# A change to a kernel

A Trainium2 kernel in raw Bass. Each change is traced through the code before it is run; then its result is given, and at the end why.

## The inputs

From the reference program:

~~~python
kernel_name = 'mk_decoder_postln_d1_seqx_r8_9a57c4'
~~~

The reference program's inputs, by name, type and shape:

~~~text
x: float32 [2, 256, 512]
ctx_4096: float32 [2, 512, 512]
L0_attn_ln_w: float32 [512]
L0_attn_ln_b: float32 [512]
L0_attn_Wq: float32 [512, 512]
L0_attn_Wk: float32 [128, 512]
L0_attn_Wv: float32 [128, 512]
L0_attn_Wo: float32 [512, 512]
L0_xattn_x1_scale: float32 [1]
L0_xattn_x1_zp: float32 [1]
L0_xattn_x2_scale: float32 [1]
L0_xattn_x2_zp: float32 [1]
L0_ffn_gate_qweight: int32 [64, 1376]
L0_ffn_gate_scales: float32 [4, 1376]
L0_ffn_gate_qzeros: int32 [4, 172]
L0_ffn_gate_g_idx: int32 [512]
L0_ffn_up_qweight: int32 [64, 1376]
L0_ffn_up_scales: float32 [4, 1376]
L0_ffn_up_qzeros: int32 [4, 172]
L0_ffn_up_g_idx: int32 [512]
L0_ffn_down_qweight: int32 [172, 512]
L0_ffn_down_scales: float32 [10, 512]
L0_ffn_down_qzeros: int32 [10, 64]
L0_ffn_down_g_idx: int32 [1376]
~~~

## The kernel

This version passes the check below. Parts that the changes do not touch are left out, as marked.

~~~python
from contextlib import ExitStack
import concourse.bass as bass
from concourse import mybir
F32, BF16, FP16, I32 = mybir.dt.float32, mybir.dt.bfloat16, mybir.dt.float16, mybir.dt.int32
ALU, ACT, AX = mybir.AluOpType, mybir.ActivationFunctionType, mybir.AxisListType
P = 128
B, S, D = 2, 256, 512
TILES = B * S // P
TPB = S // P
DC = D // P
HEADS, KV, DH = 32, 8, 16
REP = HEADS // KV
QKC = (HEADS + KV) * DH // P
WQ, WK, WV = 0, HEADS * DH, (HEADS + KV) * DH
WALL = (HEADS + 2 * KV) * DH
HALF = P // 2
QKW = P + HALF
SET = 8
SETS = HEADS // SET
PAIRS = SET // 2
KROWS = 4 * DH + 2
INTER = 1376
FC = -(-INTER // P)
GU, GD = D // P, INTER // P
MAGIC = 12582912.0
QB = 127.0
LN_EPS = 1e-5
ACT_MIN = 1e-5
PIECES = [(0, 512), (512, 512), (1024, INTER - 1024)]
def fwidth(j):
    return min(P, INTER - j * P)
def down_rows(j):
    if j < 8:
        return j, 8
    if j < 10:
        return 1024 + (j - 8), 2
    return 1280, 1
def gather_units():
    return [("gu", (m, c, p)) for p in range(len(PIECES)) for m in (1, 0) for c in range(DC)] + \
           [("down", j) for j in range(FC)]
def post_steps(b):
    return [(k, b) for k in ("attn_max", "attn_round", "attn_T", "attn_proj", "attn_ln", "ln_round", "ln_T",
                             "ctx_mm", "ctx_ln", "x2_T")]
SLOTS = B * SETS * PAIRS
MAX_LEAD = 8
SPLIT_END_AT = 4
CTX_REST_AT = 12
GU_SLOTS = 16
POST_FIRST, POST_END = 2, 8
DOWN_FIRST = 4
FFN_FIRST, FFN_EARLY = 8, 8
FILL = (1, 1, 0, 2, 1, 1, 1, 1, 1, 2)
DOWN_EARLY = 1
DOWN_CUTS = [(0, 4), (4, 8), (8, FC)]
def spread(steps, first, last):
    return [(first + n * (last - first) // len(steps), step) for n, step in enumerate(steps)]
def make_plan():
    ctx = [("ctx_op", (b, part, k)) for b in range(B) for part in range(2) for k in range(4)]
    plan = [("const", 0), ("wsum", 0), ("ln1_stats", 0), ("ln1", 0), ("xqT", 0), ("xqT", 1), ("ln1_stats", 1),
            ("wscale", 0), ("ln1", 1)] + ctx[:3] + [("xqT", 2)] + ctx[3:4] + [("xqT", 3)] + ctx[4:10] + \
# ... lines 61 to 74 left out
    def max_steps(first, last):
        out = []
        for kind, (s, q, pair) in maxima[first:last]:
            out.append((kind, (s, q, pair)))
            if (q, pair) == (0, 0) and s >= 1:
                out.append(("maxT", s - 1))
            if pair == PAIRS - 1:
                out.append(("max_end", (s, q)))
        if first < len(maxima) <= last:
            out.append(("maxT", B * SETS - 1))
        return out
    extra = {z: [] for z in range(SLOTS + 1)}
    gather = gather_units()
    gu, down = gather[:6 * 4], gather[6 * 4:]
# ... lines 89 to 92 left out
    ffn = [("ffn", (0, j)) for j in range(FC)]
    for z, step in spread(ffn[:FFN_EARLY], half + FFN_FIRST, SLOTS):
        extra[z].append(step)
    ffn = ffn[FFN_EARLY:]
# ... lines 97 to 114 left out
            plan += ms[:1] + st + e[:1] + ms[1:] + values + e[1:]
        if z in (8, 9):
            plan += [("ctx_sum", z - 8)]
    plan += [("pv", SLOTS // 2 - 1), ("norm", B * SETS - 1)]
    post = post_steps(1)
    fill = ffn[:]
    for u in range(TPB):
# ... lines 122 to 130 left out
    return split_units(plan)
def split_units(plan):
    out, late = [], []
    for step in plan:
# ... lines 135 to 146 left out
def decoder_layer(nc, x, ctx, wT, woT, ln_w, ln_b, qscal, gidx, sc_all, zq_all, qg, qu, qd, cst, shifts, out):
    plan = make_plan()
    with ExitStack() as stack:
        def sb(name, shape, dt):
            return stack.enter_context(nc.sbuf_tensor(name, shape, dt))
        def sem(name):
            return stack.enter_context(nc.semaphore(name))
# ... lines 154 to 157 left out
        region_a = sb("region_a", [P, FC * 2 * S], F32)
        w_raw = region_a[:, 0:DC * WALL].rearrange("p (c n) -> p c n", c=DC)
        wo_raw = region_a[:, DC * WALL:DC * (WALL + D)].rearrange("p (c n) -> p c n", c=DC)
        s_f32 = region_a[:, 0:INTER]
        s_rest = region_a[:, INTER:2 * INTER]
        s_part = region_a[:, 2 * INTER:2 * INTER + INTER // 2].bitcast(BF16)
        hT = region_a[:, 0:FC * S].rearrange("p (j t) -> p j t", j=FC)
        tern = sb("tern", [P, DC * (QKC * QKW + P)], BF16)
        w_qk = tern[:, 0:DC * QKC * QKW].rearrange("p (k n) -> p k n", n=QKW)
        w_v = tern[:, DC * QKC * QKW:DC * (QKC * QKW + P)].rearrange("p (c n) -> p c n", c=DC)
# ... lines 168 to 171 left out
        w_f32 = region_a[:, FC * 2 * S - 2 * D - 128:FC * 2 * S - 128].rearrange("p (a n) -> p a n", a=2)
        w_down = [region_a[:, FC * S + j * D:FC * S + (j + 1) * D] for j in range(DOWN_EARLY)] + \
# ... lines 174 to 200 left out
        ident = sb("ident", [P, P], F32)
# ... lines 202 to 208 left out
        small = sb("small", [P, 64], F32)
# ... lines 210 to 218 left out
        gate_act = trig
        rowcode = probs_flat[:, 2 * D:2 * D + 3 * P].rearrange("p (m r) -> p m r", m=3)
        zq = probs_flat[:, 2 * D + 3 * P:2 * D + 3 * P + INTER // 8].bitcast(I32)
        ones = probs_flat[:, 2 * D - P:2 * D]
        diag = probs_flat[:, 0:TILES * P].rearrange("p (u t) -> p u t", u=TILES)
        w_abs = probs_flat[:, DC * D:2 * DC * D].rearrange("p (c n) -> p c n", c=DC)
        def w_halves(m, c, piece):
            n0, nn = PIECES[piece]
            both = w_gu[:, m, c, n0:n0 + nn].bitcast(FP16)
            return both[:, 0:nn], both[:, nn:2 * nn]
        def tmp16(u):
            return tmp[:, u, 0, 0:D // 2].bitcast(BF16)
        magic = small[:, 0:1]
        half_neg = small[:, 1:2]
# ... lines 233 to 240 left out
        off1, off2, ss = small[:, 26:27], small[:, 27:28], small[:, 28:29]
        ss_off1, ss_off2, ss_off12 = small[:, 29:30], small[:, 30:31], small[:, 31:32]
        r_term = small[:, 32:36]
        s_max, s_top = small[:, 41:42], small[:, 42:43]
        s_bits = small[:, 43:46].bitcast(I32)
        power = small[:, 46:48]
        row_power, gate_half, gate_up_half = small[:, 48:49], small[:, 49:50], small[:, 50:51]
        is_gu = small[:, 52:54]
        st_bank = stack.enter_context(nc.psum_tensor("st_bank", [P, 4, 512], F32))
        dve_bank = [stack.enter_context(nc.psum_tensor(f"dve_bank{i}", [P, 512], F32)) for i in range(2)]
        pv_bank = stack.enter_context(nc.psum_tensor("pv_bank", [P, 512], F32))
        act_bank = stack.enter_context(nc.psum_tensor("act_bank", [P, 512], F32))
# ... lines 253 to 259 left out
        bank_full, bank_free = sem("bank_full"), sem("bank_free")
# ... lines 261 to 276 left out
        high_w, low_w = sem("high_w"), sem("low_w")
        smax_ready, power_ready, x2_halved, x2_split = sem("smax_ready"), sem("power_ready"), sem("x2_halved"), sem("x2_split")
        s_powered = sem("s_powered")
        onehotT_ready, srows_ready = sem("onehotT_ready"), sem("srows_ready")
        x1_ready, x1_scaled, x1_rounded, x1_cast = sem("x1_ready"), sem("x1_scaled"), sem("x1_rounded"), sem("x1_cast")
        x2_ready = sem("x2_ready")
        tanh_ready, h_ready = sem("tanh_ready"), sem("h_ready")
        turned_ready, high_ready = sem("turned_ready"), sem("high_ready")
        s_split, s_rest_ready = sem("s_split"), sem("s_rest_ready")
        z_ints_ready, z_ready = sem("z_ints_ready"), sem("z_ready")
        unpacked, nib_ready = sem("unpacked"), sem("nib_ready")
# ... lines 288 to 290 left out
        scratch = nc.dram_tensor("qk_scratch", [B, QKC, 2, P, S], FP16, kind="Internal").ap()
        units = gather_units()
        qk_steps = [i for kind, i in plan if kind == "qk"]
        st_items, n = {}, 0
        for kind, i in plan:
# ... lines 296 to 299 left out
        for kind, i in plan:
# ... lines 301 to 307 left out
        def wait_taken(eng, item):
            eng.wait_ge(pair_free[item % 2], item // 2 + 1)
        def wait_exp(eng, n, part):
            wait_taken(eng, st_items["st", (n, part)])
# ... lines 312 to 314 left out
        for kind, i in plan:
# ... lines 316 to 319 left out
        def unit_size(unit):
            kind, i = unit
            return (P, PIECES[i[2]][1]) if kind == "gu" else (fwidth(i), D)
        class Ring:
            def __init__(self, slots):
                self.n, self.slots = 0, slots
            def fill(self, eng, free):
                if self.n >= self.slots:
                    eng.wait_ge(free, self.n - self.slots + 1)
                self.n += 1
                return (self.n - 1) % self.slots
            def take(self, eng, full):
                self.n += 1
                eng.wait_ge(full, self.n)
                return (self.n - 1) % self.slots
        class Pairs:
            def __init__(self):
                self.n = 0
            def fill(self, pe):
                if self.n >= 2:
                    pe.wait_ge(pair_free[self.n % 2], self.n // 2)
                self.n += 1
                return (self.n - 1) % 2
            def take(self, eng=None):
                self.n += 1
                if eng is not None:
                    eng.wait_ge(pair_full, self.n)
                return (self.n - 1) % 2
# ... lines 348 to 410 left out
        def _(pe):
            ring, aring, pairs = Ring(2), Ring(1), Pairs()
            rows = [0]
            def transpose_rows(k, t=None):
                if t is None:
                    rows[0] += 1
                    pe.wait_ge(rowq_ready, rows[0])
                else:
                    pe.wait_ge(x1_cast, t + 1)
                aring.fill(pe, abank_done)
                dst = act_bank[:, 0:D // 2].bitcast(BF16)
                src = tmp16(k)
                for c in range(DC):
                    last = pe.transpose(dst[:, c * P:(c + 1) * P], src[:, c * P:(c + 1) * P], ident16[:, :])
                last.then_inc(abank_full, 1)
            for kind, i in plan:
# ... lines 427 to 457 left out
                if kind == "scale_power" and i == 1:
                    pe.wait_ge(smax_ready, 1)
                    k = ring.fill(pe, bank_free)
                    pe.matmul(dve_bank[k][0:1, 0:2 * GU], s_max[0:2 * GU, :], ident[0:2 * GU, 0:2 * GU],
                              start=True, stop=True).then_inc(bank_full, 1)
                if kind == "scale_power" and i == 2:
                    pe.wait_ge(smax_ready, 2)
                    k = ring.fill(pe, bank_free)
                    pe.matmul(dve_bank[k][:, 0:2], ones[0:1, :], s_bits[0:1, 1:3].bitcast(F32),
                              start=True, stop=True).then_inc(bank_full, 1)
                if kind == "ctx_sum":
                    pe.wait_ge(ctx_ready, 2 * (i + 1))
# ... lines 470 to 482 left out
                if kind == "max":
                    s, q, pair = i
                    b, h0 = s // SETS, SET * (s % SETS)
                    if q == 0 and pair == 0 and s % SETS < 2:
                        pe.wait_ge(stack_ready[b][s % SETS], 16 * (8 if s % SETS == 0 else 4))
                    k = ring.fill(pe, bank_free)
                    for e in range(2):
# ... lines 490 to 596 left out
                if kind == "ffn":
# ... lines 598 to 600 left out
                    if j % 4 == 0:
                        pe.wait_ge(low_w, 2 * DC * (j // 4 + 1))
                    if j == 0:
                        pe.wait_ge(x2_split, TPB * (b + 1))
# ... lines 605 to 615 left out
                if kind == "down_mm":
                    b, u, cut = i
                    j0, j1 = DOWN_CUTS[cut]
                    if u == 0:
                        pe.wait_ge(h_ready, FC * b + j1)
                        if b == 0:
                            for j in range(j0, j1):
                                wait_taken(pe, st_items["down", j])
                    if cut == 0 and b == 0:
                        if u == 0:
                            pe.wait_ge(oT_ready, B * SETS)
                        else:
                            pe.wait_ge(down_free, u)
                    if cut == 0 and b > 0:
                        down_k = ring.fill(pe, bank_free)
                    bank = dve_bank[down_k] if b > 0 else pv_bank
                    for j in range(j0, j1):
                        w = fwidth(j)
                        last = pe.matmul(bank[:, :], hT[0:w, j, u * P:(u + 1) * P], w_down[j][0:w, :],
                                         start=(j == 0), stop=(j == FC - 1))
                    if j1 == FC:
                        last.then_inc(bank_full if b > 0 else down_full, 1)
        @block.scalar
        def _(act):
            aring, pairs = Ring(1), Pairs()
            rows_scaled = [0]
            def scale_rows(src):
                for u in range(TPB):
                    rows_scaled[0] += 1
                    act.wait_ge(norm_ready, rows_scaled[0])
                    act.activation(tmp[:, u, 1, :], src(u), ACT.Copy, scale=amax[:, u, 2:3]).then_inc(scaled_ready, 1)
            def evacuate_rows(t):
                aring.take(act, abank_full)
                act.activation(rowT[:, :, t * P:(t + 1) * P],
                               act_bank[:, 0:D // 2].bitcast(BF16).rearrange("p (c t) -> p c t", c=DC),
                               ACT.Copy).then_inc(abank_done, 1)
            def cast(n):
                kk, nn = unit_size(units[n])
                act.wait_ge(unpacked, n + 1)
                if n >= 2:
                    wait_taken(act, st_items[units[n - 2]])
                act.activation(nib16[0:kk, n % 2, 0:nn], nibbles[0:kk, n % 2, 0:nn], ACT.Copy).then_inc(nib_ready, 1)
            for j in range(SET):
                act.dma_start(trig[j::SET, :, :].rearrange("d a t -> d (a t)"), cst[0:DH, P:P + 2 * S]).then_inc(in_trig, 16)
            for kind, i in plan:
                if kind == "wsum":
# ... lines 662 to 668 left out
                if kind == "wscale":
# ... lines 670 to 674 left out
                    act.activation(turned[:, :, QKC - 1, :, :], raw[:, :, QKC - 1, :, :], ACT.Copy, scale=wscale[:, 1:2])
                    act.activation(w_raw[:, :, WV:WALL], w_raw[:, :, WV:WALL], ACT.Copy, scale=wscale[:, 2:3]).then_inc(w_scaled, 1)
                    act.activation(wo_raw, wo_raw, ACT.Copy, scale=wscale[:, 3:4]).then_inc(w_scaled, 1)
                if kind == "xqT":
                    evacuate_rows(i)
                if kind == "qk":
                    b, c = i
                    n = qk_steps.index(i)
                    act.wait_ge(turned_ready, n + 1)
                    act.activation(qk_halves[b][:, c, 0, :], tmp[:, n % 2, 1, 0:S], ACT.Copy).then_inc(high_ready, 1)
                if kind == "v":
                    aring.take(act, abank_full)
# ... lines 687 to 706 left out
                if kind == "onehots":
                    n0, n1 = 8 * i, min(19, 8 * i + 8)
                    aring.take(act, abank_full)
                    act.activation(onehot[:, n0:n1, :],
                                   act_bank[:, :].bitcast(BF16).rearrange("p (k r) -> p k r", r=P)[:, 0:n1 - n0, :],
                                   ACT.Copy).then_inc(abank_done, 1)
                if kind == "split":
                    act.wait_ge(in_sc, 32)
                    act.wait_ge(power_ready, 1)
                    act.activation(s_f32[0:96, :], s_f32[0:96, :], ACT.Copy, scale=row_power[0:96, :]).then_inc(s_powered, 1)
                    act.wait_ge(s_powered, 1)
                    act.activation(s_rows[0:32, :], s_f32[0:32, :], ACT.Copy).then_inc(s_split, 1)
                    act.activation(s_part[0:96, :], s_f32[0:96, :], ACT.Copy).then_inc(s_split, 1)
                if kind == "split_end":
                    act.wait_ge(s_rest_ready, 1)
                    act.activation(s_rows[32:64, :], s_rest[32:64, :], ACT.Copy).then_inc(s_split, 1)
                    act.activation(s_part[64:96, :], s_rest[64:96, :], ACT.Copy).then_inc(s_split, 1)
                    cast(0)
                if kind == "pre":
# ... lines 726 to 728 left out
                    if n >= 2:
                        wait_taken(act, st_items[units[n - 2]])
                    act.activation(nib16[0:kk, n % 2, 0:nn], st_bank[0:kk, 2 * a, 0:nn], ACT.Copy).then_inc(centred_ready, 1)
                    if n + 1 < len(units):
                        cast(n + 1)
                    if n >= 1 and units[n - 1][0] == "gu":
                        wait_taken(act, st_items[units[n - 1]])
                        act.activation(w_halves(*units[n - 1][1])[0], w_f32[:, (n - 1) % 2, 0:unit_size(units[n - 1])[1]],
                                       ACT.Copy).then_inc(high_w, 1)
                if kind == "maxT":
                    s = i
                    aring.take(act, abank_full)
                    if s >= 2:
                        act.wait_ge(m_stacked[s % 2], 32 * (s // 2))
                    act.activation(maxT[:, s % 2, :], act_bank[0:2 * SET, 0:S // 2].bitcast(FP16), ACT.Copy).then_inc(abank_done, 1)
                if kind == "st":
                    n, part = i
# ... lines 746 to 751 left out
                if kind == "pv" and i % TPB == TPB - 1:
                    s = i // TPB
                    act.wait_ge(probs_used, i + 1)
                    if s >= 2:
                        act.wait_ge(attn_ready, s - 1)
                    act.activation(oT[:, s % 2, :], pv_bank[:, :], ACT.Copy).then_inc(oT_ready, 1)
                if kind == "attn_max":
                    scale_rows(lambda u: attn[:, u, :])
# ... lines 760 to 774 left out
                if kind == "x2_T":
                    for u in range(TPB):
                        t = TPB * i + u
                        aring.take(act, abank_full)
                        act.activation(tmp[:, u, 0, :], act_bank[:, :], ACT.Copy).then_inc(abank_done, 1)
                    for u in range(TPB):
                        t = TPB * i + u
                        act.wait_ge(abank_done, taken["x2_T", i, u])
                        act.activation(x2_high[:, :, t * P:(t + 1) * P], tmp[:, u, 0, :].rearrange("p (c t) -> p c t", c=DC),
                                       ACT.Copy).then_inc(x2_halved, 1)
                if kind == "ffn":
                    b, j = i
                    n = b * FC + j
                    w = fwidth(j)
                    act.wait_ge(bank_full, ffn_items[i] + 1)
                    if n >= 2:
                        act.wait_ge(h_ready, n - 1)
                    act.activation(gate_act[0:w, n % 2, :], dve_bank[ffn_items[i] % 2][0:w, 0:S], ACT.Tanh,
                                   scale=gate_half[0:w, :]).then_inc(tanh_ready, 1)
        @block.gpsimd
        def _(pool):
            n = 0
            steps = [0]
            def done(ins):
                steps[0] += 1
                ins.then_inc(pool_step, 1)
                pool.wait_ge(pool_step, steps[0])
            done(pool.memset(v_rows[:, :, :, :], 0.0))
            pool.memset(v_rows[:, :, :, DH:DH + 1], 1.0).then_inc(v_cleared, 1)
            pool.wait_ge(v_cleared, 1)
            pool.memset(qk_stack[4 * DH:KROWS, :, HEADS:, :], -1.0).then_inc(rows_cleared, 1)
            pool.wait_ge(rows_cleared, 1)
            pool.wait_ge(const_ready, 1)
            for kind, i in plan:
                if kind in ("ln1_stats", "attn_proj", "ctx_mm", "down_out"):
                    for t in [TPB * i[0] + i[1]] if kind == "down_out" else range(TPB * i, TPB * i + TPB):
                        n += 1
                        pool.wait_ge(var_ready, n)
                        pool.tensor_tensor(rstd[:, t:t + 1], mv[:, t, 2:3], half_neg, ALU.pow).then_inc(rstd_ready, 1)
                        pool.wait_ge(rstd_ready, n)
                if kind == "pre" and units.index(i) >= 1 and units[units.index(i) - 1][0] == "gu":
                    k = units.index(i) - 1
                    high, low = w_halves(*units[k][1])
                    pool.wait_ge(high_w, k + 1)
                    pool.tensor_tensor(low, w_f32[:, k % 2, 0:unit_size(units[k])[1]], high, ALU.subtract).then_inc(low_w, 1)
                    pool.wait_ge(low_w, k + 1)
                if kind == "indices":
                    pool.wait_ge(in_s, 80)
                    f = gixf
                    done(pool.tensor_copy(f[:, 0, :], gix[:, :]))
                    gu_cols, d_cols = slice(0, 2 * DC), slice(2 * DC, 19)
                    for cols, g in ((gu_cols, GU), (d_cols, GD)):
                        done(pool.tensor_scalar(f[:, 1, cols], f[:, 0, cols], 0.0, float(g), ALU.is_lt, ALU.mult))
                    done(pool.tensor_tensor(f[:, 2, :], f[:, 0, :], f[:, 1, :], ALU.add))
                    for cols, g in ((gu_cols, GU), (d_cols, GD)):
                        done(pool.tensor_scalar(f[:, 0, cols], f[:, 2, cols], 0.0, float(g - 1), ALU.max, ALU.min))
                    for k in range(19):
                        done(pool.tensor_scalar(onehotT[:, k, :], rowcode[:, 0 if k < DC else 1 if k < 2 * DC else 2, :],
                                                f[:, 0, k:k + 1], None, ALU.is_equal))
                    pool.sem_inc(onehotT_ready, 1)
                    done(pool.memset(s_rows[96:P, :].bitcast(F32), 0.0))
                    done(pool.memset(z_rows[0:96, :].bitcast(F32), 0.0))
                if kind == "split":
                    pool.wait_ge(s_split, 2)
                    pool.tensor_tensor(s_rest[0:96, :], s_f32[0:96, :], s_part[0:96, :], ALU.subtract).then_inc(s_rest_ready, 1)
                    pool.wait_ge(s_rest_ready, 1)
                if kind == "ints":
                    pool.wait_ge(z_ints_ready, 1)
                    z = z_int[96:P, :, :]
                    for dst, src in ((z_rows[96:P, 0:1024].rearrange("p (v i) -> p v i", v=8), z[:, :, 0:128]),
                                     (z_rows[96:P, 1024:1280].rearrange("p (c i r) -> p r c i", c=2, r=4),
                                      z[:, :, 128:160].rearrange("p (r c) i -> p r c i", c=2)),
                                     (z_rows[96:P, 1280:INTER].rearrange("p (i v) -> p v i", v=8), z[:, :, 160:172])):
                        done(pool.tensor_scalar(dst, src, -1.0, -1.0, ALU.mult, ALU.add))
                    pool.sem_inc(z_ready, 1)
                if kind == "split_end":
                    pool.wait_ge(s_split, 4)
                    pool.tensor_tensor(s_rows[64:96, :], s_rest[64:96, :], s_part[64:96, :], ALU.subtract).then_inc(srows_ready, 1)
                    pool.wait_ge(srows_ready, 1)
        @block.vector
        def _(dve):
            ring = Ring(2)
            steps, lns, scaled = [0], [0], [0]
            def link(*instructions):
                for ins in instructions:
                    steps[0] += 1
                    ins.then_inc(dve_step, 1)
                dve.wait_ge(dve_step, steps[0])
            def statistics(tiles):
                link(*[dve.bn_stats(stats[:, t, 0:6], state[:, t, :]) for t in tiles])
                link(*[dve.bn_aggr(mv[:, t, 0:2], stats[:, t, 0:6]) for t in tiles])
                for t in tiles:
                    dve.tensor_scalar(mv[:, t, 2:3], mv[:, t, 1:2], LN_EPS, None, ALU.add).then_inc(var_ready, 1)
                lns[0] += len(tiles)
            def normalise(tiles):
                dve.wait_ge(rstd_ready, lns[0])
                link(*[dve.tensor_scalar(state[:, t, :], state[:, t, :], mv[:, t, 0:1], rstd[:, t:t + 1],
                                         ALU.subtract, ALU.mult) for t in tiles])
# ... lines 873 to 886 left out
            def quantise_rows(tiles, src):
                link(*[dve.tensor_reduce(amax[:, u, 0:1], src(u), AX.X, ALU.max, apply_absolute_value=True) for u in range(TPB)])
                link(*[dve.tensor_scalar(row_s[:, t, 0:1], amax[:, u, 0:1], ACT_MIN, 1.0 / QB, ALU.max, ALU.mult)
                       for u, t in enumerate(tiles)])
            for kind, i in plan:
# ... lines 892 to 961 left out
                if kind in ("qk", "qk_end"):
# ... lines 963 to 971 left out
                    if n >= 1:
                        b, c = qk_steps[n - 1]
                        dve.wait_ge(high_ready, n)
                        dve.tensor_tensor(qk_halves[b][:, c, 1, :], tmp[:, (n - 1) % 2, 1, 0:S], qk_halves[b][:, c, 0, :],
                                          ALU.subtract).then_inc(halves_ready, 1)
                    if kind == "qk":
                        dve.wait_ge(bank_free, ring.n)
                        if n >= 2:
                            dve.wait_ge(halves_ready, n - 1)
                        dve.tensor_tensor(tmp[:, n % 2, 1, 0:S], rot[:, 0:S], rot[:, S:2 * S], ALU.add).then_inc(turned_ready, 1)
                if kind == "scale_power" and i == 0:
                    dve.wait_ge(in_sc, 32)
                    dve.tensor_reduce(s_max[0:2 * GU, :], s_f32[0:2 * GU, :], AX.X, ALU.max,
                                      apply_absolute_value=True).then_inc(smax_ready, 1)
                if kind == "scale_power" and i == 1:
                    k = ring.take(dve, bank_full)
                    dve.tensor_reduce(s_top[0:1, :], dve_bank[k][0:1, 0:2 * GU], AX.X, ALU.max).then_inc(bank_free, 1)
                    dve.wait_ge(bank_free, ring.n)
                    link(dve.tensor_scalar(s_top[0:1, :], s_top[0:1, :], 2.0 ** -50, None, ALU.max))
                    link(dve.tensor_scalar(s_bits[0:1, 0:1], s_top[0:1, :].bitcast(I32), 23, None, ALU.logical_shift_right))
                    link(dve.tensor_scalar(s_bits[0:1, 1:2], s_bits[0:1, 0:1], -1, 262, ALU.mult, ALU.add),
                         dve.tensor_scalar(s_bits[0:1, 2:3], s_bits[0:1, 0:1], -8, None, ALU.add))
                    dve.tensor_scalar(s_bits[0:1, 1:3], s_bits[0:1, 1:3], 23, None, ALU.logical_shift_left).then_inc(smax_ready, 1)
                if kind == "scale_power" and i == 2:
                    k = ring.take(dve, bank_full)
                    dve.tensor_copy(power, dve_bank[k][:, 0:2]).then_inc(bank_free, 1)
                    dve.wait_ge(bank_free, ring.n)
                    dve.scalar_tensor_tensor(out=row_power, in0=is_gu[:, 0:1], scalar=power[:, 0:1], in1=is_gu[:, 1:2],
                                             op0=ALU.mult, op1=ALU.add).then_inc(power_ready, 1)
                    link(dve.tensor_scalar(gate_half, power[:, 1:2], 0.5, None, ALU.mult))
                    link(dve.tensor_tensor(gate_up_half, gate_half, power[:, 1:2], ALU.mult))
                if kind == "ctx_sum":
                    b = i
                    if b == 0:
                        dve.wait_ge(halves_ready, len(qk_steps))
                    k = ring.take(dve, bank_full)
                    dve.tensor_scalar(corr[:, b, :], dve_bank[k][:, :], ss_off1, ss_off12, ALU.mult, ALU.add).then_inc(bank_free, 1)
                if kind == "ints":
                    dve.wait_ge(in_sc, 32)
# ... lines 1011 to 1021 left out
                if kind == "max":
                    s, q, pair = i
                    k = ring.take(dve, bank_full)
                    dve.tensor_reduce(mrow[:, q, 0, 2 * pair:2 * pair + 2],
                                      dve_bank[k][:, :].rearrange("p (e k) -> p e k", e=2), AX.X, ALU.max).then_inc(bank_free, 1)
                if kind == "max_end":
                    s, q = i
# ... lines 1029 to 1031 left out
                    link(dve.tensor_tensor(mhalf[:, q, 0, :], mrow[:, q, 0, :], mrow[:, q, 0, :], ALU.max))
                    dve.tensor_tensor(mhalf[:, q, 1, :], mrow[:, q, 0, :], mhalf[:, q, 0, :], ALU.subtract).then_inc(m_ready, 1)
                    dve.wait_ge(m_ready, TPB * s + q + 1)
                if kind in ("gu", "down"):
                    n = units.index((kind, i))
                    kk, nn = unit_size(units[n])
                    if i == (0, 0, 0):
                        dve.wait_ge(ctx_ready, 2 * B)
                    dst = w_f32[:, n % 2, 0:nn] if kind == "gu" else w_down[i][0:kk, :]
                    if kind == "down" and i == DOWN_EARLY:
                        wait_exp(dve, SLOTS // 2 // B - 1, 0)
                        wait_exp(dve, SLOTS // 2 // B - 1, 1)
                    item = st_items[kind, i]
                    a = item % 2
                    dve.wait_ge(centred_ready, n + 1)
                    if kind == "gu" and n >= 2:
                        dve.wait_ge(low_w, n - 1)
                    dve.tensor_tensor(dst, nib16[0:kk, n % 2, 0:nn], st_bank[0:kk, 2 * a + 1, 0:nn],
                                      ALU.mult).then_inc(pair_free[a], 1)
# ... lines 1051 to 1095 left out
                if kind == "ctx_mm":
# ... lines 1097 to 1101 left out
                    for t in tiles:
                        k = ring.take(dve, bank_full)
                        dve.scalar_tensor_tensor(out=state[:, t, :], in0=dve_bank[k][:, :], scalar=ss, in1=state[:, t, :],
                                                 op0=ALU.mult, op1=ALU.add).then_inc(bank_free, 1)
                    dve.wait_ge(bank_free, ring.n)
                    statistics(tiles)
# ... lines 1108 to 1111 left out
                if kind == "x2_T":
                    for u in range(TPB):
                        t = TPB * i + u
                        dve.wait_ge(x2_halved, t + 1)
                        dve.tensor_tensor(x2_low[:, :, t * P:(t + 1) * P], tmp[:, u, 0, :].rearrange("p (c t) -> p c t", c=DC),
                                          x2_high[:, :, t * P:(t + 1) * P], ALU.subtract).then_inc(x2_split, 1)
                if kind == "ffn":
                    b, j = i
# ... lines 1120 to 1122 left out
                    dve.wait_ge(tanh_ready, n + 1)
                    g = gate_act[0:w, n % 2, :]
                    link(dve.scalar_tensor_tensor(out=g, in0=g, scalar=1.0, in1=dve_bank[k][0:w, 0:S], op0=ALU.add, op1=ALU.mult))
                    link(dve.scalar_tensor_tensor(out=hT[0:w, j, :], in0=g, scalar=gate_up_half[0:w, :], in1=dve_bank[k][0:w, S:2 * S],
                                                  op0=ALU.mult, op1=ALU.mult))
                    dve.sem_inc(h_ready, 1)
                    dve.sem_inc(bank_free, 1)
                if kind == "down_out":
# ... lines 1131 to 1135 left out
                    else:
                        src, freed = dve_bank[ring.take(dve, bank_full)], bank_free
                    row = state[:, t, :].rearrange("p (i v) -> p v i", v=8)
                    dve.tensor_tensor(row, row, src[:, :].rearrange("p (v i) -> p v i", v=8), ALU.add).then_inc(freed, 1)
                    dve.wait_ge(freed, u + 1 if b == 0 else ring.n)
                    statistics([t])
                    normalise([t])
                    dve.sem_inc(out_ready, 1)
def kernel(**inputs):
# ... lines 1145 to 1148 left out
    def pack(m):
        return np.ascontiguousarray(m.reshape(-1, P, m.shape[1]).transpose(1, 0, 2))
# ... lines 1151 to 1178 left out
        row = part % 32 - r0
# ... lines 1180 to 1206 left out
    args = [nc.dram_tensor(n, v.shape, mybir.dt.from_np(v.dtype), kind="ExternalInput").ap() for n, v in arrays.items()]
    out = nc.dram_tensor("out", (B, S, D), F32, kind="ExternalOutput").ap()
# ... lines 1209 to 1212 left out
~~~

## The check

Each version is built for the chip and then run in the instruction-level simulator with its race detector on. The run must end, and the outputs must be finite and agree with the reference within bounds. A version can fail by a data race, a semaphore race, a deadlock, NaN or inf, wrong values, a read of memory that it has not written, or a refusal by the build. The simulator fills memory that was never written with NaN and refuses most reads of bytes that still belong to an earlier tile.

## Change 1, to the kernel above

~~~diff
--- before.py
+++ after.py
@@ -23,6 +23,7 @@
 FC = -(-INTER // P)
 GU, GD = D // P, INTER // P
 MAGIC = 12582912.0
+H_DOWN, H_UP = 2.0 ** -29, 2.0 ** 29
 QB = 127.0
 LN_EPS = 1e-5
 ACT_MIN = 1e-5
@@ -115,7 +116,7 @@
             plan += ms[:1] + st + e[:1] + ms[1:] + values + e[1:]
         if z in (8, 9):
             plan += [("ctx_sum", z - 8)]
-    plan += [("pv", SLOTS // 2 - 1), ("norm", B * SETS - 1)]
+    plan += [("pv", SLOTS // 2 - 1), ("norm", B * SETS - 1), ("last_high", 0)]
     post = post_steps(1)
     fill = ffn[:]
     for u in range(TPB):
@@ -161,7 +162,8 @@
         s_f32 = region_a[:, 0:INTER]
         s_rest = region_a[:, INTER:2 * INTER]
         s_part = region_a[:, 2 * INTER:2 * INTER + INTER // 2].bitcast(BF16)
-        hT = region_a[:, 0:FC * S].rearrange("p (j t) -> p j t", j=FC)
+        h_high, h_low = (region_a[:, n * FC * S // 2:(n + 1) * FC * S // 2].bitcast(FP16).rearrange("p (j t) -> p j t", j=FC)
+                         for n in range(2))
         tern = sb("tern", [P, DC * (QKC * QKW + P)], BF16)
         w_qk = tern[:, 0:DC * QKC * QKW].rearrange("p (k n) -> p k n", n=QKW)
         w_v = tern[:, DC * QKC * QKW:DC * (QKC * QKW + P)].rearrange("p (c n) -> p c n", c=DC)
@@ -226,6 +228,11 @@
             n0, nn = PIECES[piece]
             both = w_gu[:, m, c, n0:n0 + nn].bitcast(FP16)
             return both[:, 0:nn], both[:, nn:2 * nn]
+        def down_halves(j):
+            both = w_down[j][0:fwidth(j), :].bitcast(FP16)
+            return both[:, 0:D], both[:, D:2 * D]
+        def unit_halves(unit):
+            return w_halves(*unit[1]) if unit[0] == "gu" else down_halves(unit[1])
         def tmp16(u):
             return tmp[:, u, 0, 0:D // 2].bitcast(BF16)
         magic = small[:, 0:1]
@@ -241,10 +248,11 @@
         off1, off2, ss = small[:, 26:27], small[:, 27:28], small[:, 28:29]
         ss_off1, ss_off2, ss_off12 = small[:, 29:30], small[:, 30:31], small[:, 31:32]
         r_term = small[:, 32:36]
-        s_max, s_top = small[:, 41:42], small[:, 42:43]
-        s_bits = small[:, 43:46].bitcast(I32)
-        power = small[:, 46:48]
-        row_power, gate_half, gate_up_half = small[:, 48:49], small[:, 49:50], small[:, 50:51]
+        s_max, s_top = small[:, 41:42], small[:, 42:44]
+        s_bits = small[:, 44:50].bitcast(I32)
+        power = small[:, 54:58]
+        row_power, gate_half, out_scale = small[:, 58:59], small[:, 59:60], small[:, 60:61]
+        down_power = small[:, 61:62]
         is_gu = small[:, 52:54]
         st_bank = stack.enter_context(nc.psum_tensor("st_bank", [P, 4, 512], F32))
         dve_bank = [stack.enter_context(nc.psum_tensor(f"dve_bank{i}", [P, 512], F32)) for i in range(2)]
@@ -281,6 +289,7 @@
         x1_ready, x1_scaled, x1_rounded, x1_cast = sem("x1_ready"), sem("x1_scaled"), sem("x1_rounded"), sem("x1_cast")
         x2_ready = sem("x2_ready")
         tanh_ready, h_ready = sem("tanh_ready"), sem("h_ready")
+        h_halved, h_split = sem("h_halved"), sem("h_split")
         turned_ready, high_ready = sem("turned_ready"), sem("high_ready")
         s_split, s_rest_ready = sem("s_split"), sem("s_rest_ready")
         z_ints_ready, z_ready = sem("z_ints_ready"), sem("z_ready")
@@ -458,12 +467,13 @@
                 if kind == "scale_power" and i == 1:
                     pe.wait_ge(smax_ready, 1)
                     k = ring.fill(pe, bank_free)
-                    pe.matmul(dve_bank[k][0:1, 0:2 * GU], s_max[0:2 * GU, :], ident[0:2 * GU, 0:2 * GU],
+                    groups = 2 * GU + GD
+                    pe.matmul(dve_bank[k][0:1, 0:groups], s_max[0:groups, :], ident[0:groups, 0:groups],
                               start=True, stop=True).then_inc(bank_full, 1)
                 if kind == "scale_power" and i == 2:
                     pe.wait_ge(smax_ready, 2)
                     k = ring.fill(pe, bank_free)
-                    pe.matmul(dve_bank[k][:, 0:2], ones[0:1, :], s_bits[0:1, 1:3].bitcast(F32),
+                    pe.matmul(dve_bank[k][:, 0:4], ones[0:1, :], s_bits[0:1, 2:6].bitcast(F32),
                               start=True, stop=True).then_inc(bank_full, 1)
                 if kind == "ctx_sum":
                     pe.wait_ge(ctx_ready, 2 * (i + 1))
@@ -617,10 +627,9 @@
                     b, u, cut = i
                     j0, j1 = DOWN_CUTS[cut]
                     if u == 0:
-                        pe.wait_ge(h_ready, FC * b + j1)
+                        pe.wait_ge(h_split, FC * b + j1)
                         if b == 0:
-                            for j in range(j0, j1):
-                                wait_taken(pe, st_items["down", j])
+                            pe.wait_ge(low_w, len(units) - FC + j1)
                     if cut == 0 and b == 0:
                         if u == 0:
                             pe.wait_ge(oT_ready, B * SETS)
@@ -631,8 +640,11 @@
                     bank = dve_bank[down_k] if b > 0 else pv_bank
                     for j in range(j0, j1):
                         w = fwidth(j)
-                        last = pe.matmul(bank[:, :], hT[0:w, j, u * P:(u + 1) * P], w_down[j][0:w, :],
-                                         start=(j == 0), stop=(j == FC - 1))
+                        tokens = slice(u * P, (u + 1) * P)
+                        high, low = down_halves(j)
+                        for n, (lhs, rhs) in enumerate(((h_high, high), (h_high, low), (h_low, high))):
+                            last = pe.matmul(bank[:, :], lhs[0:w, j, tokens], rhs,
+                                             start=(j == 0 and n == 0), stop=(j == FC - 1 and n == 2))
                     if j1 == FC:
                         last.then_inc(bank_full if b > 0 else down_full, 1)
         @block.scalar
@@ -655,6 +667,13 @@
                 if n >= 2:
                     wait_taken(act, st_items[units[n - 2]])
                 act.activation(nib16[0:kk, n % 2, 0:nn], nibbles[0:kk, n % 2, 0:nn], ACT.Copy).then_inc(nib_ready, 1)
+            def high_part(n):
+                kk, nn = unit_size(units[n])
+                wait_taken(act, st_items[units[n]])
+                if units[n] == ("down", DOWN_EARLY):
+                    wait_exp(act, SLOTS // 2 // B - 1, 0)
+                    wait_exp(act, SLOTS // 2 // B - 1, 1)
+                act.activation(unit_halves(units[n])[0], w_f32[0:kk, n % 2, 0:nn], ACT.Copy).then_inc(high_w, 1)
             for j in range(SET):
                 act.dma_start(trig[j::SET, :, :].rearrange("d a t -> d (a t)"), cst[0:DH, P:P + 2 * S]).then_inc(in_trig, 16)
             for kind, i in plan:
@@ -731,10 +750,10 @@
                     act.activation(nib16[0:kk, n % 2, 0:nn], st_bank[0:kk, 2 * a, 0:nn], ACT.Copy).then_inc(centred_ready, 1)
                     if n + 1 < len(units):
                         cast(n + 1)
-                    if n >= 1 and units[n - 1][0] == "gu":
-                        wait_taken(act, st_items[units[n - 1]])
-                        act.activation(w_halves(*units[n - 1][1])[0], w_f32[:, (n - 1) % 2, 0:unit_size(units[n - 1])[1]],
-                                       ACT.Copy).then_inc(high_w, 1)
+                    if n >= 1:
+                        high_part(n - 1)
+                if kind == "last_high":
+                    high_part(len(units) - 1)
                 if kind == "maxT":
                     s = i
                     aring.take(act, abank_full)
@@ -788,9 +807,11 @@
                     w = fwidth(j)
                     act.wait_ge(bank_full, ffn_items[i] + 1)
                     if n >= 2:
-                        act.wait_ge(h_ready, n - 1)
+                        act.wait_ge(h_split, n - 1)
                     act.activation(gate_act[0:w, n % 2, :], dve_bank[ffn_items[i] % 2][0:w, 0:S], ACT.Tanh,
                                    scale=gate_half[0:w, :]).then_inc(tanh_ready, 1)
+                    act.wait_ge(h_ready, n + 1)
+                    act.activation(h_high[0:w, j, :], gate_act[0:w, n % 2, :], ACT.Copy).then_inc(h_halved, 1)
         @block.gpsimd
         def _(pool):
             n = 0
@@ -799,6 +820,12 @@
                 steps[0] += 1
                 ins.then_inc(pool_step, 1)
                 pool.wait_ge(pool_step, steps[0])
+            def low_part(n):
+                kk, nn = unit_size(units[n])
+                high, low = unit_halves(units[n])
+                pool.wait_ge(high_w, n + 1)
+                pool.tensor_tensor(low, w_f32[0:kk, n % 2, 0:nn], high, ALU.subtract).then_inc(low_w, 1)
+                pool.wait_ge(low_w, n + 1)
             done(pool.memset(v_rows[:, :, :, :], 0.0))
             pool.memset(v_rows[:, :, :, DH:DH + 1], 1.0).then_inc(v_cleared, 1)
             pool.wait_ge(v_cleared, 1)
@@ -812,12 +839,17 @@
                         pool.wait_ge(var_ready, n)
                         pool.tensor_tensor(rstd[:, t:t + 1], mv[:, t, 2:3], half_neg, ALU.pow).then_inc(rstd_ready, 1)
                         pool.wait_ge(rstd_ready, n)
-                if kind == "pre" and units.index(i) >= 1 and units[units.index(i) - 1][0] == "gu":
-                    k = units.index(i) - 1
-                    high, low = w_halves(*units[k][1])
-                    pool.wait_ge(high_w, k + 1)
-                    pool.tensor_tensor(low, w_f32[:, k % 2, 0:unit_size(units[k])[1]], high, ALU.subtract).then_inc(low_w, 1)
-                    pool.wait_ge(low_w, k + 1)
+                if kind == "pre" and units.index(i) >= 1:
+                    low_part(units.index(i) - 1)
+                if kind == "last_high":
+                    low_part(len(units) - 1)
+                if kind == "ffn":
+                    b, j = i
+                    n = b * FC + j
+                    w = fwidth(j)
+                    pool.wait_ge(h_halved, n + 1)
+                    pool.tensor_tensor(h_low[0:w, j, :], gate_act[0:w, n % 2, :], h_high[0:w, j, :], ALU.subtract).then_inc(h_split, 1)
+                    pool.wait_ge(h_split, n + 1)
                 if kind == "indices":
                     pool.wait_ge(in_s, 80)
                     f = gixf
@@ -981,25 +1013,29 @@
                         dve.tensor_tensor(tmp[:, n % 2, 1, 0:S], rot[:, 0:S], rot[:, S:2 * S], ALU.add).then_inc(turned_ready, 1)
                 if kind == "scale_power" and i == 0:
                     dve.wait_ge(in_sc, 32)
-                    dve.tensor_reduce(s_max[0:2 * GU, :], s_f32[0:2 * GU, :], AX.X, ALU.max,
+                    dve.tensor_reduce(s_max[0:2 * GU + GD, :], s_f32[0:2 * GU + GD, :], AX.X, ALU.max,
                                       apply_absolute_value=True).then_inc(smax_ready, 1)
                 if kind == "scale_power" and i == 1:
                     k = ring.take(dve, bank_full)
-                    dve.tensor_reduce(s_top[0:1, :], dve_bank[k][0:1, 0:2 * GU], AX.X, ALU.max).then_inc(bank_free, 1)
+                    link(dve.tensor_reduce(s_top[0:1, 0:1], dve_bank[k][0:1, 0:2 * GU], AX.X, ALU.max))
+                    dve.tensor_reduce(s_top[0:1, 1:2], dve_bank[k][0:1, 2 * GU:2 * GU + GD], AX.X, ALU.max).then_inc(bank_free, 1)
                     dve.wait_ge(bank_free, ring.n)
                     link(dve.tensor_scalar(s_top[0:1, :], s_top[0:1, :], 2.0 ** -50, None, ALU.max))
-                    link(dve.tensor_scalar(s_bits[0:1, 0:1], s_top[0:1, :].bitcast(I32), 23, None, ALU.logical_shift_right))
-                    link(dve.tensor_scalar(s_bits[0:1, 1:2], s_bits[0:1, 0:1], -1, 262, ALU.mult, ALU.add),
-                         dve.tensor_scalar(s_bits[0:1, 2:3], s_bits[0:1, 0:1], -8, None, ALU.add))
-                    dve.tensor_scalar(s_bits[0:1, 1:3], s_bits[0:1, 1:3], 23, None, ALU.logical_shift_left).then_inc(smax_ready, 1)
+                    link(dve.tensor_scalar(s_bits[0:1, 0:2], s_top[0:1, :].bitcast(I32), 23, None, ALU.logical_shift_right))
+                    link(dve.tensor_scalar(s_bits[0:1, 2:4], s_bits[0:1, 0:2], -1, 262, ALU.mult, ALU.add),
+                         dve.tensor_scalar(s_bits[0:1, 4:6], s_bits[0:1, 0:2], -8, None, ALU.add))
+                    dve.tensor_scalar(s_bits[0:1, 2:6], s_bits[0:1, 2:6], 23, None, ALU.logical_shift_left).then_inc(smax_ready, 1)
                 if kind == "scale_power" and i == 2:
                     k = ring.take(dve, bank_full)
-                    dve.tensor_copy(power, dve_bank[k][:, 0:2]).then_inc(bank_free, 1)
+                    dve.tensor_copy(power, dve_bank[k][:, 0:4]).then_inc(bank_free, 1)
                     dve.wait_ge(bank_free, ring.n)
-                    dve.scalar_tensor_tensor(out=row_power, in0=is_gu[:, 0:1], scalar=power[:, 0:1], in1=is_gu[:, 1:2],
+                    link(dve.tensor_tensor(down_power, is_gu[:, 1:2], power[:, 1:2], ALU.mult))
+                    dve.scalar_tensor_tensor(out=row_power, in0=is_gu[:, 0:1], scalar=power[:, 0:1], in1=down_power,
                                              op0=ALU.mult, op1=ALU.add).then_inc(power_ready, 1)
-                    link(dve.tensor_scalar(gate_half, power[:, 1:2], 0.5, None, ALU.mult))
-                    link(dve.tensor_tensor(gate_up_half, gate_half, power[:, 1:2], ALU.mult))
+                    link(dve.tensor_scalar(gate_half, power[:, 2:3], 0.5, None, ALU.mult),
+                         dve.scalar_tensor_tensor(out=out_scale, in0=power[:, 2:3], scalar=H_UP, in1=power[:, 2:3],
+                                                  op0=ALU.mult, op1=ALU.mult))
+                    link(dve.tensor_tensor(out_scale, out_scale, power[:, 3:4], ALU.mult))
                 if kind == "ctx_sum":
                     b = i
                     if b == 0:
@@ -1037,14 +1073,11 @@
                     kk, nn = unit_size(units[n])
                     if i == (0, 0, 0):
                         dve.wait_ge(ctx_ready, 2 * B)
-                    dst = w_f32[:, n % 2, 0:nn] if kind == "gu" else w_down[i][0:kk, :]
-                    if kind == "down" and i == DOWN_EARLY:
-                        wait_exp(dve, SLOTS // 2 // B - 1, 0)
-                        wait_exp(dve, SLOTS // 2 // B - 1, 1)
+                    dst = w_f32[0:kk, n % 2, 0:nn]
                     item = st_items[kind, i]
                     a = item % 2
                     dve.wait_ge(centred_ready, n + 1)
-                    if kind == "gu" and n >= 2:
+                    if n >= 2:
                         dve.wait_ge(low_w, n - 1)
                     dve.tensor_tensor(dst, nib16[0:kk, n % 2, 0:nn], st_bank[0:kk, 2 * a + 1, 0:nn],
                                       ALU.mult).then_inc(pair_free[a], 1)
@@ -1123,7 +1156,7 @@
                     dve.wait_ge(tanh_ready, n + 1)
                     g = gate_act[0:w, n % 2, :]
                     link(dve.scalar_tensor_tensor(out=g, in0=g, scalar=1.0, in1=dve_bank[k][0:w, 0:S], op0=ALU.add, op1=ALU.mult))
-                    link(dve.scalar_tensor_tensor(out=hT[0:w, j, :], in0=g, scalar=gate_up_half[0:w, :], in1=dve_bank[k][0:w, S:2 * S],
+                    link(dve.scalar_tensor_tensor(out=g, in0=g, scalar=0.5 * H_DOWN, in1=dve_bank[k][0:w, S:2 * S],
                                                   op0=ALU.mult, op1=ALU.mult))
                     dve.sem_inc(h_ready, 1)
                     dve.sem_inc(bank_free, 1)
@@ -1136,7 +1169,8 @@
                     else:
                         src, freed = dve_bank[ring.take(dve, bank_full)], bank_free
                     row = state[:, t, :].rearrange("p (i v) -> p v i", v=8)
-                    dve.tensor_tensor(row, row, src[:, :].rearrange("p (v i) -> p v i", v=8), ALU.add).then_inc(freed, 1)
+                    dve.scalar_tensor_tensor(out=row, in0=src[:, :].rearrange("p (v i) -> p v i", v=8), scalar=out_scale, in1=row,
+                                             op0=ALU.mult, op1=ALU.add).then_inc(freed, 1)
                     dve.wait_ge(freed, u + 1 if b == 0 else ring.n)
                     statistics([t])
                     normalise([t])
~~~

### Trace

1. Hunks in order.
 - New constants `H_DOWN`, `H_UP`.
 - A plan item `("last_high", 0)` after the last `norm`.
 - `hT` (F32) becomes `h_high`, `h_low` (FP16) in `region_a`.
 - Helpers `down_halves` and `unit_halves`.
 - `small` columns 42 to 61 are reassigned.
 - New semaphores `h_halved`, `h_split`.
 - PE `scale_power` grows to 18 groups and 4 columns.
 - PE `down_mm` gets new waits and three FP16 products per j.
 - ACT gets `high_part` for every unit, `last_high`, and a second activation in `ffn`.
 - Pool gets `low_part` for every unit, `last_high`, and an `ffn` step.
 - DVE gets two maxima and powers, all units written to `w_f32`, a rescaled `ffn`, and `out_scale` in `down_out`.

2. Layout. FC = 11 and S = 256, so `region_a` has 5632 words. `h_high` is words 0 to 1408 and `h_low` is 1408 to 2816, exactly the old `hT` bytes. `w_down[0]` is 2816 to 3328. `w_f32` is 5632-1024-128 = 4480 to 5504. These are disjoint. The places of `w_down[1..10]` are left out. `down_halves` takes 512 words as 1024 FP16, split at D = 512: both halves fit.

3. Columns of `small`: `s_top` 42:44, `s_bits` 44:50, `is_gu` 52:54, `power` 54:58, then 58, 59, 60, 61. No printed pair overlaps and the width is 64. Lines 233 to 240 are left out, so a hidden view there cannot be tested.

4. Are the powers put in the right columns? `s_bits[0:2]` holds the exponents E of (gate/up, down). Columns 2:4 are 262-E, that is 2^(135-E), and 4:6 are E-8, that is 2^(E-135). PE broadcasts `s_bits[0:1, 2:6]`, so `power` is (gu up, down up, gu inverse, down inverse). `gate_half` uses `power[:, 2:3]`, the gu inverse. `out_scale` is p2 * 2^29 * p2, then times `power[:, 3:4]`. The stored h is 0.5 * 2^-29 * raw gate * raw up * (1+tanh), so the product restores the true value. The clamp 2^-50 gives E at least 77, 262-77 = 185, a legal exponent.

5. Does the reduction over rows 8 to 17 read unwritten bytes? Rows 8 to 17 are the down scales, only D = 512 of whose columns a down unit uses. The old `split` already scaled all of `s_f32[0:96, :]`, and words 0 to 1376 were also `w_raw` before. Stale finite values would merely raise `s_top`; a power of two that is applied and undone stays consistent. `in_sc >= 32` still orders the read.

6. DVE links. `link(...)` closes the first reduction into `s_top[0:1, 0:1]`; the second increments `bank_free`, waited on before the clamp. `down_power` is linked before `row_power` reads it as in1. `out_scale` is linked before its in-place product. The matmul `s_max[0:18, :]` by `ident[0:18, 0:18]` has K = 18, M = 1, N = 18: legal, 18 columns of one bank.

7. FP16 range. Scales lie below 2^9 after the power, and a centred nibble of about 16 gives at most about 2^13, below 65504. A gate sum over 512 products of such weights with unit-size rows is near 2^15 to 2^17, so gate * up is near 2^30 to 2^35, and times 2^-29 gives 2 to 64. High plus low carries about 22 bits; the dropped low*low term is negligible.

8. Staging `w_f32` for unit n. DVE waits `low_w >= n-1`, that is units 0 to n-2 turned into low parts. Unit 2 waits for 1, unit 24 (down 0) for 23, unit 34 for 33. Each low part follows `high_w >= n+1`, so ACT's read of the same buffer is done too. Pool does unit n-1 at `pre` n and unit 34 at `last_high`, so `low_w` ends at 35. The buffer is free at each write.

9. The removed DVE `wait_exp` pair. It guarded writes to `w_down[1]` onward. The writers are now ACT, which carries both waits in `high_part` for `("down", 1)`, and Pool, which starts only after `high_w`. SLOTS//2//B-1 = 7; `st` 7 belongs to the first half, while downs start at slot half+4. ACT therefore waits on work behind it in the plan. The pair moved with the write.

10. PE `down_mm`, b = 0. Cut (0,4) waits `low_w >= 35-11+4` = 28, cut (4,8) 32, cut (8,11) 35. Down j is unit 24+j, so 24+j1 counts exactly the needed parts. `last_high` stands before the tail in which the remaining downs are consumed. `start` is true only for j = 0, n = 0, and `stop` only for j = 10, n = 2: 33 matmuls form one group in one bank. Both operands are FP16 with w rows, w = 96 for j = 10.

11. The `ffn` chain, n = b*11+j. DVE: tanh_ready n+1, g in place twice, linked, `h_ready`. ACT: `h_ready >= n+1`, `h_high`, `h_halved`. Pool: `h_halved >= n+1`, `h_low`, `h_split`. Reuse of `gate_act[n % 2]`: for n = 2 ACT waits `h_split >= 1`, which means Pool finished n = 0, and ACT's own read preceded that. For n = 21 it waits 20. PE waits `h_split >= 11*b + j1`, which covers both halves.

12. Could b = 1 overwrite `h_high` while PE still reads b = 0? The old writer was DVE, with its ordering in plan position or in left-out lines 1120 to 1122. The new writers run only after DVE's `h_ready` for the same n, so any wait DVE made before it is inherited.

13. Could the new ACT waits close a cycle? At `ffn` ACT waits for DVE's same item, whose only demand on ACT printed is `tanh_ready`, incremented just before. At `pre` n ACT now also waits for down unit n-1 on DVE. If `split_units` put an `ffn` or post step between `pre` n and unit n-1, DVE would wait for an ACT instruction behind the blocked one. The gate/up units already used this wait with the same splitting, but they need not sit beside `ffn` steps; the placement lines (89 to 92, 97 to 114, 122 to 130, 135 to 146) are left out, so this stays unresolved and no failure follows from printed lines. Pool waits only on the same or earlier items.

14. `down_out`: in0 is one PSUM tensor, in1 and the scalar are SBUF, so the single PSUM input rule of the Trainium skill's page "PSUM — Partial Sum Buffer" holds. Pool's operands `w_f32`, `gate_act` and both halves are SBUF, as that page's ban on GpSimd in PSUM demands.

15. Weighing. Scaling, counts, layouts and buffer reuse close. The riskiest new access is ACT's and Pool's write into `w_down[1..10]`, closed by the `wait_exp` pair in `high_part` followed by `high_w`. The residual doubt is a cycle at `pre` for down units, resting on unseen plan lines. The forecast is a pass.

Verdict before the run: it passes the check (chance of passing: 77 in 100).

### Result

The version deadlocked.

~~~text
DeadlockException: Deadlock detected!
simulate(): machine quiescent with 19 timeline(s) still parked — deadlock:
  core 0 I-1422: parked on SemWait { wait: SyncWait { sync_type: semaphore, id: 172, ant_name: Some("h_split"), wait_mode: sem_ge_imm, wait_value: Some(11), wait_reg: None }, receive_overhead_ns: 12 }
  core 0 I-147: parked on SemWait { wait: SyncWait { sync_type: semaphore, id: 184, ant_name: Some("out_ready"), wait_mode: sem_ge_imm, wait_value: Some(1), wait_reg: None }, receive_overhead_ns: 0 }
  core 0 I-2465: parked on SemWait { wait: SyncWait { sync_type: semaphore, id: 164, ant_name: Some("x1_ready"), wait_mode: sem_ge_imm, wait_value: Some(3), wait_reg: None }, receive_overhead_ns: 8 }
  core 0 I-2780: parked on SemWait { wait: SyncWait { sync_type: semaphore, id: 128, ant_name: Some("rstd_ready"), wait_mode: sem_ge_imm, wait_value: Some(10), wait_reg: None }, receive_overhead_ns: 8 }
[cut]
~~~

## Trying a fix

PE waits for `h_split` 11, cut (8, 11) at b = 0. `rstd_ready` 10 is the wait in `normalise`: lns[0] is 10 after `ln1_stats` 0 and 1, `attn_proj` 0, `ctx_mm` 0 and `attn_proj` 1, two tiles each. Pool makes `rstd_ready` and counts tiles in `n`, which must be 8 before `attn_proj` 1. The added line `n = b * FC + j` in Pool's `ffn` step overwrites that count. If `ffn` (0, 9) comes last before it, as FILL makes likely, `n` becomes 10 at the ninth tile: the ninth increment leaves `rstd_ready` at 9 and Pool waits for 10 itself. DVE and the remaining `ffn` step then stop. The step needs its own index name; renaming there leaves the tile counter untouched. `low_part(n)` has a local `n`, and no other printed engine keeps such a counter.

~~~diff
--- before.py
+++ after.py
@@ -846,9 +846,9 @@
                 if kind == "ffn":
                     b, j = i
-                    n = b * FC + j
+                    item = b * FC + j
                     w = fwidth(j)
-                    pool.wait_ge(h_halved, n + 1)
-                    pool.tensor_tensor(h_low[0:w, j, :], gate_act[0:w, n % 2, :], h_high[0:w, j, :], ALU.subtract).then_inc(h_split, 1)
-                    pool.wait_ge(h_split, n + 1)
+                    pool.wait_ge(h_halved, item + 1)
+                    pool.tensor_tensor(h_low[0:w, j, :], gate_act[0:w, item % 2, :], h_high[0:w, j, :], ALU.subtract).then_inc(h_split, 1)
+                    pool.wait_ge(h_split, item + 1)
                 if kind == "indices":
                     pool.wait_ge(in_s, 80)
~~~

With `item`, Pool's `n` counts only tiles and reaches 16 after the four `down_out` tiles, matching the DVE's `lns[0]`; the `ffn` waits keep their values. No increment or byte changes. What remains is a fault that the stop hid: the reuse of `h_high` and `h_low` at b = 1, which rests on left-out DVE waits, or the FP16 accuracy. Both look sound from the printed lines, so a pass is expected. Chance of passing: 84 in 100.

The patched version passed the check.

The run confirms the rename as a cure: the program ends with right values, though not run on a chip. It gives up nothing of the change and adds no order. The interleaving with `ffn` (0, 9) stays a guess at left-out lines. "no other printed engine keeps such a counter": DVE keeps `lns[0]`, in a list that no printed step rebinds. The message names no engine, so its wait for `rstd_ready` 10 may be Pool's own rather than the one in `normalise`.

## Why change 1 failed

The rule comes from the code: a semaphore wait must name a count that can be reached by increments that are not themselves held behind that wait. Before the change Pool's `n` was altered only by `n += 1`; the old `pre` branch used `k`. The same unreachable wait would stop a chip (not run); the Trainium skill's page "Debugging Trainium Hangs" lists unsatisfiable semaphore waits as a cause of hangs.

The trace in hindsight. Step 11 fell short, though the waits that it lists hold. It wrote "The `ffn` chain, n = b*11+j" and checked the handshakes inside the chain, assuming that `n` was private to the branch. No step looked at Pool's other use of the name, which the printed `n = 0` at the top of the Pool function and `n += 1` show.

A failure was provable without the order in the left-out lines, if the plan holds each item once. The four kinds cover 4 + 4 + 4 + 4 = 16 tiles, and Pool raises `rstd_ready` once for each, so it can reach 16 at most. PE needs `h_split` at 22 for the last product of batch 1, which leaves `n` = 21 on Pool, and the `down_out` that follows would wait for at least 22.

Step 13's "Pool waits only on the same or earlier items" is false for the same reason. Its open doubt, a cycle at `pre` through `wait_taken`, is not this fault; the patched version keeps those lines and passed. Step 15 ranked the risks without this one, and its statement that the counts close is false, since the tile count did not.

To carry over. When a change adds a branch to an engine's plan loop, check every name that it assigns against counters carried across iterations, and compare each resulting wait value with the increments that can come before the wait is passed.
